# A change to a kernel

A Trainium2 kernel in raw Bass. Each change is traced through the code before it is run; then its result is given, and at the end why.

## The inputs

From the reference program:

~~~python
kernel_name = 'mk_flamingo_gated_d1_seqx_r4_4a5adc'
~~~

The reference program's inputs, by name, type and shape:

~~~text
x: float32 [32, 128, 1024]
ctx_4096: float32 [32, 128, 1024]
g_xattn: float32 [1]
g_ffn: float32 [1]
L0_xattn_Wq: float32 [1024, 1024]
L0_xattn_bq: float32 [1024]
L0_xattn_Wk: float32 [1024, 256]
L0_xattn_bk: float32 [256]
L0_xattn_Wv: float32 [1024, 256]
L0_xattn_bv: float32 [256]
L0_xattn_Wo: float32 [1024, 1024]
L0_xattn_bo: float32 [1024]
L0_ffn_weight: float32 [1024, 1024]
L0_ffn_bias: float32 [1024]
L0_ffn_lora_A: float32 [3, 16, 1024]
L0_ffn_lora_B: float32 [3, 1024, 16]
L0_ffn_lora_start_indices: int32 [4]
~~~

## The kernel

This version passes the check below. Parts that the changes do not touch are left out, as marked.

~~~python
from contextlib import ExitStack
import concourse.bass as bass
from concourse import mybir
F32 = mybir.dt.float32
F32R = mybir.dt.float32r
I32 = mybir.dt.int32
ALU = mybir.AluOpType
ACT = mybir.ActivationFunctionType
AX_X = mybir.AxisListType.X
P = 128
BATCHES = 32
EMBED = 1024
KC = EMBED // P
NUM_KV = 8
GROUPS = 4
DH = 32
KVD = NUM_KV * DH
HALF = EMBED // 2
UNITS = 8
SCALE = float(DH) ** -0.5
EPS = 1e-5
ADAPTERS = 3
RANK = 16
LR = ADAPTERS * RANK
LO_ROW = 64
STACK = LO_ROW + LR
DMA = 16
TERMS = 3
GROUP_MM = KC * TERMS
class Batch:
    def __init__(self, offset, pair=0):
        self.n = pair * 2 + offset if not isinstance(pair, int) else 2 * pair + offset
        self.par = offset % 2
        self.earlier = pair + offset // 2
        self.pair, self.offset = pair, offset
    def __add__(self, k):
        return Batch(self.offset + k, self.pair)
    def exists(self):
        return not isinstance(self.n, int) or 0 <= self.n < BATCHES
    def at(self, n):
        return isinstance(self.n, int) and self.n == n
def need(engine, semaphore, count):
    if not isinstance(count, int) or count > 0:
        engine.wait_ge(semaphore, count)
def unit_of(a, s):
    return (a, s) if s >= 0 else (a + (-1), s + UNITS)
def flat(t):
    return t.rearrange("p a b -> p (a b)") if len(t.shape) == 3 else t.rearrange("p a b c -> p (a b c)")
class Shared:
    def __init__(self, nc, ctx, x, at_dram):
        def sb(name, shape, dt=F32):
            return ctx.enter_context(nc.sbuf_tensor(name, shape, dt))
        def sem(name):
            return ctx.enter_context(nc.semaphore(name))
# ... lines 55 to 71 left out
        self.bank = [ctx.enter_context(nc.psum_tensor(f"bank{i}", [P, HALF], F32)) for i in range(8)]
        self.o_ps = self.bank[0:2]
        self.at_stored = [sem(f"at_stored{i}") for i in range(2)]
# ... lines 75 to 82 left out
    def wo_stage(self, w):
        return (self.raw_c + self.raw_x)[w % 4]
    def wo_part(self, w, t):
        k = 2 * (w % 4)
        return self.wos[w // 4][t][:, k:k + 2, :]
    def load_at(self, sp, b):
        need(sp, self.at_lo, b.n - 1)
        need(sp, self.at_stored[b.par], (b.earlier + 1) * DMA)
        sp.dma_start(self.raw_c[b.par][:, :], self.at_dram[b.n]).then_inc(self.at_loaded[b.par], DMA)
    def load_x_in(self, sp, b):
        need(sp, self.x1_ready, b.n * 2 - 2)
        sp.dma_start(self.raw_x[b.par][:, :], self.x[b.n]).then_inc(self.x_in_loaded[b.par], DMA)
    def high_at(self, act, b):
        need(act, self.at_loaded[b.par], (b.earlier + 1) * DMA)
        need(act, self.o_done, b.n * 2 - 2)
        self.nc.scalar.activation(flat(self.atT[b.par][0][:, :, :]), self.raw_c[b.par][:, :],
                                  ACT.Copy).then_inc(self.at_hi, 1)
    def low_at(self, engine, ops, b):
        need(engine, self.at_hi, b.n + 1)
        hi, lo = (flat(t[:, :, :]) for t in self.atT[b.par])
        ops.tensor_tensor(lo, self.raw_c[b.par][:, :], hi, ALU.subtract).then_inc(self.at_lo, 1)
    def bias_x(self, pool, b):
        need(pool, self.x_in_loaded[b.par], (b.earlier + 1) * DMA)
        t = self.raw_x[b.par][:, :]
        self.nc.gpsimd.tensor_tensor(t, t, self.bo_row[:, :], ALU.add).then_inc(self.x_biased, 1)
    def out_matmul(self, b, g, r):
        k, term = divmod(r, TERMS)
        return self.nc.tensor.matmul(self.o_ps[g][:, :], self.atT[b.par][term // 2][:, k, :],
                                     self.wos[g][term % 2][:, k, :], start=(r == 0), stop=(r == GROUP_MM - 1))
def attention_phase(nc, shared, x, x_t, ctx_in, g_xattn, g_ffn, wq, bq, wk, bk, wv, bv, wo, bo, starts, at_dram):
    with ExitStack() as ctx:
        def sb(name, shape, dt=F32):
            return ctx.enter_context(nc.sbuf_tensor(name, shape, dt))
        def sem(name):
            return ctx.enter_context(nc.semaphore(name))
# ... lines 118 to 123 left out
        moments_dram = nc.dram_tensor("moments", (BATCHES, P, 2), F32).ap()
# ... lines 125 to 161 left out
        at_stored = shared.at_stored
# ... lines 163 to 180 left out
        PARTS = {"c": 2, "x": 2, "q": 4, "k": 2}
        def count(kind, b, part):
            return b.n * PARTS[kind] + part + 1
        def context_slots(a, lows):
            return (0, 2) if a.at(-2) else (4, 5) if lows else (1, 4)
        X_SLOTS = (6, 7)
        CENTRE_SLOT, SCALE_SLOT = 0, 4
        def centre_slot(a):
            return SCALE_SLOT if a.at(-2) else 3 if a.at(-1) or a.at(0) else CENTRE_SLOT
        def stats_slot(a):
            return 6 if a.at(-2) else 5 if a.at(-1) else 2
        def raw_part(part):
            return slice(part * HALF, (part + 1) * HALF)
        def left_bank(kind, b, part):
            if kind == "q":
                return (qT_by_act, qT_by_dve)[part % 2], b.n * 2 + part // 2 + 1
            if kind == "p":
                return probsT_ready[part % 2], b.n * 4 + part // 2 + 1
            return (kD_by_act, kD_by_dve)[part], b.n + 1
        def fills(a):
            return [(None, None), (None, ("q", a, 2)), (None, ("q", a, 3)), (("k", a + 1, 0), None),
                    (None, ("k", a + 1, 1)), (None, ("q", a + 1, 0)),
                    (("q", a + 1, 1), None), (None, None)]
        def fill_in(a, s, late):
            if s < 0:
                a, s = a + (-1), s + UNITS
            f = fills(a)[s][late]
            return f if f is not None and f[1].exists() else None
        PLACES = [(s, step) for s in range(UNITS) for step in range(3) if step or s in (3, 6)]
        def turn_bank(s, step):
            return turn_ps[PLACES.index((s % UNITS, step)) % len(turn_ps)]
# ... lines 212 to 227 left out
        def group_of(a, m):
            i, r = divmod(m, GROUP_MM)
            return (a + 1, i + 1, r) if i < 2 else (a + 2, 0, r)
        def mm_bank(b, g):
            return mm_ps[(b.par + g) % 2]
        KV_STAGES = KC // 2
        STAGES = 3 * KV_STAGES
        SPLITS = {(-2, 0): [0], (-2, 1): [1], (-2, 2): [2], (-2, 3): [3], (-2, 5): [4], (-2, 6): [5],
# ... lines 236 to 238 left out
        def stage_count(w):
            return 2 * DMA + DMA * (w // 4)
        def stage_parts(w):
            k = 2 * (w % KV_STAGES)
            g = w // KV_STAGES
            hi, lo = (t[:, k:k + 2, :] if g == 0 else t[:, k:k + 2, (g - 1) * HALF:g * HALF]
                      for t in (wqs if g else wkv))
            return stage_tiles[w % 4].rearrange("p (k n) -> p k n", k=2), hi, lo
        def stages_in(a, s):
            return SPLITS.get((a.n, s), []) if isinstance(a.n, int) else []
        def twice(keys):
            return keys[:, :].rearrange("p (g d) -> p g d", d=DH).unsqueeze(2).broadcast_to(
                [P, NUM_KV, 2, DH])
        loop_pairs = 14
        before = [Batch(a) for a in (-2, -1, 0)]
        after = [Batch(a) for a in range(2 * loop_pairs + 1, BATCHES + 1)]
        def late_slot(a, s):
            return (a.n - 30) * UNITS + s if isinstance(a.n, int) and a.n >= 30 else None
        WO_HI, AT_HI, AT_LO, BIAS_X = (1, 2, 3, 4, 5, 6, 7, 8), (9, 11), (10, 12), (13, 14)
        BO_SLOT = BIAS_X[0] - 1
        OUT_MM, MM_PER_SLOT = 10, 6
        def split_in(a, s, behind):
            t = late_slot(a, s)
            return WO_HI.index(t - behind) if t is not None and t - behind in WO_HI else None
        def iterations(engine, body, first=before[1:]):
            for a in first:
                body(a)
            with engine.Fori(0, loop_pairs) as pair:
                body(Batch(1, pair))
                body(Batch(2, pair))
            for a in after:
                body(a)
        block = ctx.enter_context(nc.Block())
        @block.sync
        def _(sp):
# ... lines 274 to 277 left out
            def load_c(b):
                if b.exists():
                    need(sp, lo_ready["c"], (b + (-2)).n * 2 + 2)
                    sp.dma_start(c_raw[b.par][:, :], ctx_in[b.n]).then_inc(c_loaded[b.par], DMA)
            def load_xt(b):
                if b.exists():
                    need(sp, lo_ready["x"], (b + (-2)).n * 2 + 2)
                    sp.dma_start(xt_raw[b.par][:, :], x_t[b.n]).then_inc(xt_loaded[b.par], DMA)
            def load_x(b):
                if b.exists():
                    need(sp, stats_ready, b.n * 2)
                    sp.dma_start(x_nat[:, :], x[b.n]).then_inc(x_loaded, DMA)
            def store_moments(b):
                if b.exists():
                    need(sp, rstd_ready, b.n + 1)
                    sp.dma_start(moments_dram[b.n], mean_var[:, :]).then_inc(moments_stored, DMA)
            def spread_moments(b):
                if b.exists():
                    need(sp, moments_stored, (b.n + 1) * DMA)
                    sp.dma_start(moments[b.par][:, :, :],
                                 moments_dram[b.n].partition_broadcast(P)).then_inc(moments_loaded[b.par], DMA)
            def load_stage(w):
                if w >= 4:
                    sp.wait_ge(weight_lo, w - 3)
                tile = stage_tiles[w % 4]
                if w < KV_STAGES:
                    t = tile.rearrange("p (k n) -> p k n", k=2)
                    sp.dma_start(t[:, :, 0:KVD], wk_v[:, 2 * w:2 * w + 2, :]).then_inc(stage_loaded[w % 4], DMA)
                    sp.dma_start(t[:, :, KVD:], wv_v[:, 2 * w:2 * w + 2, :]).then_inc(stage_loaded[w % 4], DMA)
                else:
                    g, k = w // KV_STAGES - 1, 2 * (w % KV_STAGES)
                    sp.dma_start(tile.rearrange("p (k n) -> p k n", k=2),
                                 wq_v[:, k:k + 2, g * HALF:(g + 1) * HALF]).then_inc(stage_loaded[w % 4], DMA)
            def load_wo(w):
                k, cols = 2 * (w % 4), slice(w // 4 * HALF, (w // 4 + 1) * HALF)
                if w >= 4:
                    sp.wait_ge(shared.wo_lo, w - 3)
                sp.dma_start(shared.wo_stage(w)[:, :].rearrange("p (k n) -> p k n", k=2),
                             wo_v[:, k:k + 2, cols]).then_inc(shared.wo_loaded[w % 4], DMA)
# ... lines 317 to 342 left out
            def body(a):
                load_xt(a + 3)
                load_c(a + 3)
                load_x(a + 3)
                if a.at(30):
                    sp.wait_ge(lo_ready["c"], BATCHES * 2)
                    sp.wait_ge(lo_ready["x"], BATCHES * 2)
                    for w in range(4):
                        load_wo(w)
                if a.at(31):
                    sp.wait_ge(drained, 3 * BATCHES)
                    sp.dma_start(shared.bo_row[:, :], bo.partition_broadcast(P)).then_inc(bo_loaded, DMA)
                    for i in range(2):
                        sp.wait_ge(shared.wo_lo, 5 + i)
                        shared.load_at(sp, Batch(i))
                    for i in range(2):
                        sp.wait_ge(shared.wo_lo, 7 + i)
                        shared.load_x_in(sp, Batch(i))
                b = a + (-1)
                if b.exists():
                    need(sp, at_ready, b.n * 2 + 2)
                    sp.dma_start(at_dram[b.n], at_sb[b.par][:, :]).then_inc(at_stored[b.par], DMA)
                if a.at(30):
                    for w in range(4, KC):
                        load_wo(w)
                store_moments(a + 3)
                spread_moments(a + 3)
            iterations(sp, body)
        @block.tensor
        def _(pe):
            def bank_left(a, s, step):
                last = bank_before(a, s, step)
                if last is not None:
                    need(pe, *left_bank(*last))
# ... lines 377 to 394 left out
            def project(a, first, n):
                for m in range(first, first + n):
                    b, g, r = group_of(a, m)
                    if not b.exists():
                        continue
                    k, term = divmod(r, TERMS)
                    if r in (0, GROUP_MM // 2) and g < 2:
                        src = "x" if g else "c"
                        need(pe, lo_ready[src], count(src, b, int(r > 0)))
                    if r == 0:
                        need(pe, drained, b.n * 3 + g - 1)
                    if b.at(0) and r % (2 * TERMS) == 0:
                        pe.wait_ge(weight_lo, g * KV_STAGES + r // (2 * TERMS) + 1)
                    act_t = (xT if g else ctxT)[term // 2]
                    rhs = wqs[term % 2][:, k, (g - 1) * HALF:g * HALF] if g else wkv[term % 2][:, k, :]
# ... lines 410 to 430 left out
            def turn_probs(a, slot):
                b, s = unit_of(a, slot - 2)
                if not b.exists():
                    return
                need(pe, probs_ready, b.n * UNITS + s + 1)
                bank_left(a, slot, 1)
                for q in range(4):
                    mm = nc.tensor.transpose(turn_bank(slot, 1)[:, q * P:(q + 1) * P], probs[s % 4][:, q, :],
                                             ident[:, :])
                mm.then_inc(probs_turned, 1)
# ... lines 441 to 453 left out
            def first_out_projection(a, s):
# ... lines 455 to 458 left out
                for m in range(first, min(first + MM_PER_SLOT, 2 * GROUP_MM)):
# ... lines 460 to 462 left out
                    if m == 0:
                        pe.wait_ge(shared.at_lo, 1)
                        pe.wait_ge(drained, 3 * BATCHES)
                    mm = shared.out_matmul(Batch(0), g, r)
                    if r == GROUP_MM - 1:
                        mm.then_inc(shared.o_done, 1)
            def body(a):
                for s in range(UNITS):
                    scores(a, s)
                    if s % 2 == 0:
                        sum_values(*unit_of(a, s - 4))
                        sum_values(*unit_of(a, s - 3))
                    project(a, 9 * s, 5)
                    transposes(a, s, 0)
                    turn_probs(a, s)
                    project(a, 9 * s + 5, 4)
                    first_out_projection(a, s)
                    transposes(a, s, 1)
# ... lines 481 to 485 left out
        def _(act):
            def split_stage(w):
                src, hi, _ = stage_parts(w)
                act.wait_ge(stage_loaded[w % 4], stage_count(w))
                nc.scalar.activation(hi, src, ACT.Copy).then_inc(weight_hi, 1)
            def split_wo(w):
                act.wait_ge(shared.wo_loaded[w % 4], DMA * (w // 4 + 1))
                act.wait_ge(projected, 3 * BATCHES - 2 + w // 4)
                nc.scalar.activation(shared.wo_part(w, 0), shared.wo_stage(w)[:, :].rearrange("p (k n) -> p k n", k=2),
                                     ACT.Copy).then_inc(shared.wo_hi, 1)
            def take_turned(a, s, late):
# ... lines 497 to 499 left out
                kind, b, part = f
                if kind in "qk" and part % 2:
                    return
                need(act, turned[kind], count(*f))
                ps = turn_bank(s, 2 * late)
                if kind == "k":
                    if b.at(0):
                        act.wait_ge(kd_zeroed, 4)
                    need(act, scored, b.n * UNITS - UNITS)
# ... lines 509 to 514 left out
                elif kind == "q":
                    half = part // 2
                    need(act, scored, b.n * UNITS - UNITS + 4 * half + 2)
                    nc.scalar.activation(flat(qT[:, half, 0:4, :]), ps[:, :], ACT.Copy).then_inc(qT_by_act, 1)
            def x_highs(b, part):
                if not b.exists():
                    return
                need(act, xn_ready, b.n + 1)
                need(act, projected, b.n * 3)
                nc.scalar.activation(flat(xT[0][:, 4 * part:4 * part + 4, :]), xt_raw[b.par][:, raw_part(part)],
                                     ACT.Copy).then_inc(hi_ready["x"], 1)
            def context_highs(b, part):
                if not b.exists():
                    return
                need(act, c_loaded[b.par], (b.earlier + 1) * DMA)
                need(act, projected, b.n * 3 - 2)
                nc.scalar.activation(flat(ctxT[0][:, 4 * part:4 * part + 4, :]), c_raw[b.par][:, raw_part(part)],
                                     ACT.Copy).then_inc(hi_ready["c"], 1)
            def query_highs(b, half):
                if not b.exists():
                    return
                need(act, drained, b.n * 3 + half + 2)
                need(act, turned["q"], b.n * 4 - 2 + 2 * half)
                nc.scalar.activation(q_halves[:, half, :, 0, :],
                                     flat(q_sb[:, half:half + 1]).rearrange("p (q d) -> p q d", d=DH),
                                     ACT.Copy).then_inc(q_hi_ready, 1)
            def key_highs(b):
                if not b.exists():
                    return
                need(act, keys_drained, b.n + 1)
                need(act, turned["k"], b.n * 2)
                nc.scalar.activation(k_twice[0][:, :, :, :], twice(k_sb), ACT.Copy).then_inc(k_hi_ready, 1)
            def exponentials(b, s):
                if not b.exists():
                    return
                need(act, neg_max_ready, b.n * UNITS + s + 1)
                need(act, probs_turned, b.n * UNITS + s - 3)
                for q in range(4):
                    ins = nc.scalar.activation(probs[s % 4][:, q, :], score_ps[s % 2][:, q * P:(q + 1) * P],
                                               ACT.Exp, bias=neg_max[:, s, q:q + 1], scale=SCALE,
                                               accum_out=row_sum[:, s, q:q + 1])
                ins.then_inc(exp_done, 1)
            def copy_probsT(a, slot):
                b, s = unit_of(a, slot - 2)
                if not b.exists() or s % 2:
                    return
                need(act, probs_turned, b.n * UNITS + s + 1)
                need(act, values_summed, b.n * UNITS + s - 1)
                nc.scalar.activation(flat(probsT[0][:, :, :]), turn_bank(slot, 1)[:, :],
                                     ACT.Copy).then_inc(probsT_ready[0], 1)
            def body(a):
                for s in range(UNITS):
                    take_turned(a, s - 1, 1)
                    exponentials(a, s)
                    take_turned(a, s, 0)
                    copy_probsT(a, s)
                    if s in context_slots(a, False):
                        context_highs(a + 2, context_slots(a, False).index(s))
                    if s in X_SLOTS:
                        x_highs(a + 2, X_SLOTS.index(s))
                    if s == 1:
                        key_highs(a + 1)
                    if s == 4:
                        query_highs(a + 1, 0)
                    if s == 7:
                        query_highs(a + 1, 1)
                    for w in stages_in(a, s):
                        split_stage(w)
                    w = split_in(a, s, 0)
                    if w is not None:
                        split_wo(w)
                    if late_slot(a, s) in AT_HI:
                        act.wait_ge(projected, 3 * BATCHES)
                        shared.high_at(act, Batch(AT_HI.index(late_slot(a, s))))
            body(before[0])
# ... lines 590 to 594 left out
        def _(dve):
            def split_stage(w):
                src, hi, lo = stage_parts(w)
                dve.wait_ge(weight_hi, w + 1)
                nc.vector.tensor_tensor(lo, src, hi, ALU.subtract).then_inc(weight_lo, 1)
            def split_wo(w):
                dve.wait_ge(shared.wo_hi, w + 1)
                nc.vector.tensor_tensor(shared.wo_part(w, 1), shared.wo_stage(w)[:, :].rearrange("p (k n) -> p k n", k=2),
                                        shared.wo_part(w, 0), ALU.subtract).then_inc(shared.wo_lo, 1)
            def take_turned(a, s, late):
# ... lines 605 to 607 left out
                kind, b, part = f
                if kind in "qk" and part % 2 == 0:
                    return
                ps = turn_bank(s, 2 * late)
# ... lines 612 to 620 left out
                elif kind == "q":
                    half = part // 2
                    need(dve, turned["q"], count(*f))
                    need(dve, scored, b.n * UNITS - UNITS + 4 * half + 4)
                    nc.vector.tensor_copy(flat(qT[:, half, 4:8, :]), ps[:, :]).then_inc(qT_by_dve, 1)
            def x_lows(b, part):
                if not b.exists():
                    return
                need(dve, hi_ready["x"], count("x", b, part))
                hi, lo = (flat(t[:, 4 * part:4 * part + 4, :]) for t in xT)
                nc.vector.tensor_tensor(lo, xt_raw[b.par][:, raw_part(part)], hi,
                                        ALU.subtract).then_inc(lo_ready["x"], 1)
            def context_lows(b, part):
                if not b.exists():
                    return
                need(dve, hi_ready["c"], count("c", b, part))
                hi, lo = (flat(t[:, 4 * part:4 * part + 4, :]) for t in ctxT)
                nc.vector.tensor_tensor(lo, c_raw[b.par][:, raw_part(part)], hi,
                                        ALU.subtract).then_inc(lo_ready["c"], 1)
            def drain_keys(b):
                if not b.exists():
                    return
                need(dve, projected, b.n * 3 + 1)
                need(dve, k_lo_ready, b.n)
                nc.vector.tensor_tensor(k_sb[:, :], mm_bank(b, 0)[:, 0:KVD], bkv_row[:, 0:KVD],
                                        ALU.add).then_inc(keys_drained, 1)
            def drain(b, g):
# ... lines 648 to 654 left out
                else:
                    half = g - 1
                    if b.at(0):
                        dve.wait_ge(bq_loaded, DMA)
                    need(dve, q_lo_ready, b.n * 2 - 1 + half)
# ... lines 660 to 665 left out
            def maxima(b, s):
                if not b.exists():
                    return
                need(dve, scored, b.n * UNITS + s + 1)
                nc.vector.tensor_reduce(row_max[:, s, :], score_ps[s % 2][:, :].rearrange("p (q k) -> p q k", q=4),
                                        AX_X, ALU.max).then_inc(row_max_ready, 1)
                need(dve, row_max_ready, b.n * UNITS + s + 1)
                nc.vector.tensor_scalar(neg_max[:, s, :], row_max[:, s, :], -SCALE, None,
                                        ALU.mult).then_inc(neg_max_ready, 1)
            def inverse_sums(b, s):
                if not b.exists():
                    return
                need(dve, exp_done, b.n * UNITS + s + 1)
                nc.vector.reciprocal(inv_sum[:, s, :], row_sum[:, s, :]).then_inc(inv_ready, 1)
            def copy_probsT(a, slot):
                b, s = unit_of(a, slot - 2)
                if not b.exists() or s % 2 == 0:
                    return
                need(dve, probs_turned, b.n * UNITS + s + 1)
                need(dve, values_summed, b.n * UNITS + s - 1)
                nc.vector.tensor_copy(flat(probsT[1][:, :, :]), turn_bank(slot, 1)[:, :]).then_inc(probsT_ready[1], 1)
            def copy_at(b, s):
                half, j = divmod(s, GROUPS)
                if not b.exists() or j < GROUPS - 1:
                    return
                need(dve, values_summed, b.n * UNITS + s + 1)
                if half == 0:
                    need(dve, at_stored[b.par], b.earlier * DMA)
                nc.vector.tensor_copy(at_sb[b.par][:, half * HALF:(half + 1) * HALF],
                                      at_ps[:, :]).then_inc(at_ready, 1)
            def row_stats(b):
                if not b.exists():
                    return
                need(dve, x_loaded, (b.n + 1) * DMA)
                for h in range(2):
                    nc.vector.bn_stats(stats[:, h, :], x_nat[:, h * HALF:(h + 1) * HALF]).then_inc(stats_ready, 1)
            def variance(b):
                if not b.exists():
                    return
                nc.vector.bn_aggr(mean_var[:, :], flat(stats[:, :, :])).then_inc(mean_ready, 1)
                need(dve, mean_ready, b.n + 1)
                nc.vector.tensor_scalar(var_eps[:, :], mean_var[:, 1:2], EPS, None, ALU.add).then_inc(var_ready, 1)
            def before_variance(b):
                need(dve, stats_ready, b.n * 2 + 2)
                need(dve, moments_stored, b.n * DMA)
            def centre(b):
                if not b.exists():
                    return
                need(dve, xt_loaded[b.par], (b.earlier + 1) * DMA)
                need(dve, moments_loaded[b.par], (b.earlier + 1) * DMA)
                t = xt_raw[b.par][:, :].rearrange("p (k t) -> p k t", k=KC)
                mean = moments[b.par][:, :, 0].unsqueeze(1).broadcast_to([P, KC, P])
                nc.vector.tensor_tensor(t, t, mean, ALU.subtract).then_inc(x_centred, 1)
            def scale(b):
                if not b.exists():
                    return
                need(dve, x_centred, b.n + 1)
                t = xt_raw[b.par][:, :].rearrange("p (k t) -> p k t", k=KC)
                rstd = moments[b.par][:, :, 1].unsqueeze(1).broadcast_to([P, KC, P])
                nc.vector.tensor_tensor(t, t, rstd, ALU.mult).then_inc(xn_ready, 1)
            def body(a):
                for s in range(UNITS):
                    if s == stats_slot(a) + 1 and (a + 3).exists():
                        before_variance(a + 3)
                    maxima(a, s)
                    if s == 2:
                        drain(a + 1, 0)
                    take_turned(a, s - 1, 1)
                    inverse_sums(*unit_of(a, s - 1))
                    if s == stats_slot(a) + 1:
                        variance(a + 3)
                    copy_at(*unit_of(a, s - 3))
                    if s == 0:
                        drain_keys(a + 1)
                    if s == 6:
                        drain(a + 1, 2)
                    take_turned(a, s, 0)
                    copy_probsT(a, s)
                    if s == 3:
                        drain(a + 1, 1)
                    if s in context_slots(a, True):
                        context_lows(a + 2, context_slots(a, True).index(s))
                    if s == centre_slot(a):
                        centre(a + 2)
                    if s == SCALE_SLOT:
                        scale(a + 2)
                    if s in X_SLOTS:
                        x_lows(a + 2, X_SLOTS.index(s))
                    if s == stats_slot(a):
                        row_stats(a + 3)
                    for w in stages_in(a, s):
                        split_stage(w)
                    w = split_in(a, s, 1)
                    if w is not None:
                        split_wo(w)
                    if late_slot(a, s) == BO_SLOT:
                        dve.wait_ge(shared.gates_ready, 1)
                        dve.wait_ge(bo_loaded, DMA)
                        nc.vector.tensor_scalar(shared.bo_row[:, :], shared.bo_row[:, :], shared.tanhs[:, 0:1], None,
                                                ALU.mult).then_inc(shared.bo_scaled, 1)
                    if late_slot(a, s) in AT_LO:
                        shared.low_at(dve, nc.vector, Batch(AT_LO.index(late_slot(a, s))))
# ... lines 768 to 805 left out
        def _(pool):
            nc.gpsimd.iota(batch_i[:, :], pattern=[[1, BATCHES]], base=0, channel_multiplier=0).then_inc(batch_ready, 1)
            nc.gpsimd.iota(row_i[:, :], pattern=[[0, 1]], base=0, channel_multiplier=1).then_inc(batch_ready, 1)
            nc.gpsimd.memset(ident[:, :], 0.0).then_inc(ident_zeroed, 1)
# ... lines 810 to 816 left out
            def inverse_std(b):
                if not b.exists():
                    return
                need(pool, var_ready, b.n + 1)
                nc.gpsimd.tensor_tensor(mean_var[:, 1:2], var_eps[:, :], minus_half[:, :], ALU.pow).then_inc(rstd_ready, 1)
            def divide(b, s):
                if not b.exists():
                    return
                need(pool, inv_ready, b.n * UNITS + s + 1)
                nc.gpsimd.tensor_tensor(probs[s % 4][:, :, :], probs[s % 4][:, :, :],
                                        inv_sum[:, s, :].unsqueeze(2).broadcast_to([P, 4, P]),
                                        ALU.mult).then_inc(probs_ready, 1)
            def query_lows(b, half):
                if not b.exists():
                    return
                need(pool, q_hi_ready, b.n * 2 + half + 1)
                nc.gpsimd.tensor_tensor(q_halves[:, half, :, 1, :],
                                        flat(q_sb[:, half:half + 1]).rearrange("p (q d) -> p q d", d=DH),
                                        q_halves[:, half, :, 0, :], ALU.subtract).then_inc(q_lo_ready, 1)
            def key_lows(b):
                if not b.exists():
                    return
                need(pool, k_hi_ready, b.n + 1)
                nc.gpsimd.tensor_tensor(k_twice[1][:, :, :, :], twice(k_sb), k_twice[0][:, :, :, :],
                                        ALU.subtract).then_inc(k_lo_ready, 1)
            def body(a):
                for s in range(UNITS):
                    divide(*unit_of(a, s - 1))
                    if s == 2:
                        key_lows(a + 1)
                    if s == stats_slot(a) + 1:
                        inverse_std(a + 3)
                    if s == 4:
                        query_lows(a + 1, 0)
                    if s == 7:
                        query_lows(a + 1, 1)
                    t = late_slot(a, s)
                    if t in BIAS_X:
                        if t == BIAS_X[0]:
                            pool.wait_ge(shared.bo_scaled, 1)
                        shared.bias_x(pool, Batch(BIAS_X.index(t)))
# ... lines 858 to 860 left out
def ffn_phase(nc, shared, w_t, bias, lora_a_t, lora_b_t, out):
    with ExitStack() as ctx:
        def sb(name, shape, dt=F32):
            return ctx.enter_context(nc.sbuf_tensor(name, shape, dt))
        def sem(name):
            return ctx.enter_context(nc.semaphore(name))
        bank, o_ps = shared.bank, shared.o_ps
        f_ps, turn_ps, u_ps = bank[2:4], bank[4:6], bank[6:8]
        ident, minus_half, tanhs, x_in = shared.ident, shared.minus_half, shared.tanhs, shared.raw_x
        wf_right = [sb(f"wf_right_{t}", [P, KC, HALF], F32R) for t in ("hi", "lo")]
        wfs = [[t[:, :, HALF:EMBED] for t in shared.wide], [t[:, :, :] for t in wf_right]]
        lb_hi = sb("lb_hi", [STACK, EMBED], F32R)
        lb_lo = sb("lb_lo", [LR + 1, EMBED], F32R)
        la = sb("la", [P, KC, LR])
        x1 = [sb(f"x1_{i}", [P, EMBED]) for i in range(2)]
        x2T = [sb(f"x2T_{t}", [P, KC, P], F32R) for t in ("hi", "lo")]
        x2T_full = sb("x2T_full", [P, KC, P])
        out_sb = shared.result
        spare = sb("spare", [P, EMBED])
# ... lines 880 to 885 left out
        rstd = sb("rstd2", [P, 1])
        stage_loaded = [sem(f"wf_stage_loaded{i}") for i in range(4)]
        la_loaded = sem("la_loaded")
        lb_zeroed, lb_loaded, lb_hi_ready, lb_lo_ready = (sem(n) for n in ("lb_zeroed", "lb_loaded", "lb_hi_ready", "lb_lo_ready"))
        stack_set = sem("stack_set")
        weight_hi, weight_lo = sem("w_hi"), [sem("w_lo_by_dve"), sem("w_lo_by_pool")]
        o_done, x1_ready = shared.o_done, shared.x1_ready
        stats_ready, mean_ready, var_ready, rstd_ready, x2_ready = (
            sem(n) for n in ("stats_ready2", "mean_ready2", "var_ready2", "rstd_ready2", "x2_ready"))
        x2_turned, x2_hi, x2_full, x2_lo = sem("x2_turned"), sem("x2_hi"), sem("x2_full"), sem("x2_lo")
        u_done, u_odd_ready, u_ready, u_hi, u_lo = (
            sem(n) for n in ("u_done", "u_odd_ready", "u_ready", "u_hi", "u_lo"))
        f_done, out_ready = sem("f_done"), sem("out_ready")
        out_stored = [sem(f"out_stored{i}") for i in range(2)]
        stage_tiles = shared.raw_c + [out_sb[1], spare]
        lb_stage = flat(x2T_full[:, :, :])
        def stage(w):
            return stage_tiles[w % 4][:, :].rearrange("p (k n) -> p k n", k=2)
        def weight_part(w, t):
            k = 2 * (w % 4)
            return wfs[w // 4][t][:, k:k + 2, :]
        def wait_weight_lo(engine, w):
            engine.wait_ge(weight_lo[w % 2], w // 2 + 1)
        loop_pairs = 14
        after = [Batch(a) for a in range(2 * loop_pairs + 1, BATCHES)]
        def iterations(engine, body):
            body(Batch(0))
            with engine.Fori(0, loop_pairs) as pair:
                body(Batch(1, pair))
                body(Batch(2, pair))
            for i in after:
                body(i)
        block = ctx.enter_context(nc.Block())
        @block.sync
        def _(sp):
            w_v = w_t.rearrange("(k p) n -> p k n", p=P)
            def load_stage(w):
                k, cols = 2 * (w % 4), slice(w // 4 * HALF, (w // 4 + 1) * HALF)
                if w >= 4:
                    wait_weight_lo(sp, w - 4)
                sp.dma_start(stage(w), w_v[:, k:k + 2, cols]).then_inc(stage_loaded[w % 4], DMA)
            for w in range(2):
                load_stage(w)
            sp.dma_start(la[:, :, :], lora_a_t.rearrange("(k p) r -> p k r", p=P)).then_inc(la_loaded, DMA)
            for i in range(2):
                sp.wait_ge(shared.at_stored[i], DMA * (BATCHES // 2))
            sp.wait_ge(lb_zeroed, 1)
            sp.dma_start(lb_stage[0:LR, :], lora_b_t).then_inc(lb_loaded, DMA)
            sp.dma_start(lb_stage[LR:LR + 1, :], bias.unsqueeze(0)).then_inc(lb_loaded, DMA)
            sp.dma_start(lb_stage[LO_ROW:STACK, :], lora_b_t).then_inc(lb_loaded, DMA)
            for w in range(2, KC):
                load_stage(w)
            def body(i):
                if i.at(-1):
                    for w in (4, 5):
                        wait_weight_lo(sp, w)
                if (i + 3).exists():
                    shared.load_at(sp, i + 3)
                    shared.load_x_in(sp, i + 3)
                if i.exists():
                    need(sp, out_ready, i.n * 2 + 2)
                    sp.dma_start(out[i.n], out_sb[i.par][:, :]).then_inc(out_stored[i.par], DMA)
            body(Batch(-1))
            iterations(sp, body)
            for i in range(2):
                sp.wait_ge(out_stored[i], DMA * (BATCHES // 2))
        @block.tensor
        def _(pe):
            def out_projection(b, g):
                if not b.exists():
                    return
                need(pe, shared.at_lo, b.n + 1)
                need(pe, x1_ready, b.n * 2 + g - 1)
                for r in range(GROUP_MM):
                    mm = shared.out_matmul(b, g, r)
                mm.then_inc(o_done, 1)
            def feed_forward(b, g):
                if not b.exists():
                    return
                if b.at(0):
                    for w in (4 * g + 2, 4 * g + 3):
                        wait_weight_lo(pe, w)
                    pe.wait_ge(lb_lo_ready, 1)
                need(pe, x2_lo, b.n * 2 + 2)
                need(pe, out_ready, b.n * 2 + g - 1)
                for r in range(GROUP_MM):
                    k, term = divmod(r, TERMS)
                    nc.tensor.matmul(f_ps[g][:, :], x2T[term // 2][:, k, :], wfs[g][term % 2][:, k, :],
                                     start=(r == 0), stop=False)
                need(pe, u_lo, b.n + 1)
                cols = slice(g * HALF, (g + 1) * HALF)
                nc.tensor.matmul(f_ps[g][:, :], uT[:, :], lb_hi[:, cols], start=False, stop=False)
                nc.tensor.matmul(f_ps[g][:, :], uT[0:LR + 1, :], lb_lo[:, cols], start=False,
                                 stop=True).then_inc(f_done, 1)
            def turn_x2(b):
                if not b.exists():
                    return
                need(pe, x2_ready, b.n + 1)
                for f in range(2):
                    need(pe, x2_lo, b.n * 2 + f - 1)
                    need(pe, x2_full, b.n * 2 + f - 1)
                    for i in range(4):
                        k = 4 * f + i
                        mm = nc.tensor.transpose(turn_ps[f][:, i * P:(i + 1) * P],
                                                 out_sb[b.par][:, k * P:(k + 1) * P], ident[:, :])
                    mm.then_inc(x2_turned, 1)
            def lora_down(b):
                if not b.exists():
                    return
                if b.at(0):
                    pe.wait_ge(la_loaded, DMA)
                need(pe, x2_full, b.n * 2 + 2)
                need(pe, u_ready, b.n)
                for k in range(KC):
                    row = LO_ROW * (k % 2)
                    mm = nc.tensor.matmul(u_ps[k % 2][row:row + LR, 0:P], la[:, k, :], x2T_full[:, k, :],
                                          start=(k < 2), stop=(k >= KC - 2))
                mm.then_inc(u_done, 1)
            def body(i):
                if i.exists():
                    out_projection(i + 1, 1)
                lora_down(i)
                feed_forward(i, 0)
                feed_forward(i, 1)
                out_projection(i + 2, 0)
                turn_x2(i + 1)
            body(Batch(-1))
            iterations(pe, body)
        @block.scalar
        def _(act):
            def high_x2(b):
                if not b.exists():
                    return
                if b.at(0):
                    act.wait_ge(lb_lo_ready, 1)
                need(act, f_done, b.n * 2)
                need(act, u_done, b.n)
                for f in range(2):
                    need(act, x2_turned, b.n * 2 + f + 1)
                    part = slice(4 * f, 4 * f + 4)
                    nc.scalar.activation(x2T[0][:, part, :].rearrange("p k t -> p (k t)"), turn_ps[f][:, :],
                                         ACT.Copy).then_inc(x2_hi, 1)
                    nc.scalar.activation(x2T_full[:, part, :].rearrange("p k t -> p (k t)"), turn_ps[f][:, :],
                                         ACT.Copy).then_inc(x2_full, 1)
            def body(i):
                if (i + 2).exists():
                    shared.high_at(act, i + 2)
                high_x2(i + 1)
            def split_stage(w):
                act.wait_ge(stage_loaded[w % 4], DMA * (w // 4 + 1))
                nc.scalar.activation(weight_part(w, 0), stage(w), ACT.Copy).then_inc(weight_hi, 1)
            for w in range(4):
                split_stage(w)
            act.wait_ge(lb_loaded, 3 * DMA)
            nc.scalar.activation(lb_hi[:, :], lb_stage[0:STACK, :], ACT.Copy).then_inc(lb_hi_ready, 1)
            high_x2(Batch(0))
            for w in range(4, KC):
                split_stage(w)
            iterations(act, body)
        @block.vector
        def _(dve):
            def split_stage(w):
                dve.wait_ge(weight_hi, w + 1)
                nc.vector.tensor_tensor(weight_part(w, 1), stage(w), weight_part(w, 0),
                                        ALU.subtract).then_inc(weight_lo[0], 1)
            def attended(b, g):
                if not b.exists():
                    return
                cols = slice(g * HALF, (g + 1) * HALF)
                need(dve, o_done, b.n * 2 + g + 1)
                need(dve, shared.x_biased, b.n + 1)
                need(dve, out_ready, b.n * 2 - 2)
                nc.vector.scalar_tensor_tensor(out=x1[b.par][:, cols], in0=o_ps[g][:, :], scalar=tanhs[:, 0:1],
                                               in1=x_in[b.par][:, cols], op0=ALU.mult,
                                               op1=ALU.add).then_inc(x1_ready, 1)
            def norm(b):
                if not b.exists():
                    return
                for h in range(2):
                    need(dve, x1_ready, b.n * 2 + h + 1)
                    nc.vector.bn_stats(stats[:, h, :], x1[b.par][:, h * HALF:(h + 1) * HALF]).then_inc(stats_ready, 1)
                dve.wait_ge(shared.bo_scaled, 1)
                need(dve, stats_ready, b.n * 2 + 2)
                nc.vector.bn_aggr(mean_var[:, :], stats[:, :, :].rearrange("p h s -> p (h s)")).then_inc(mean_ready, 1)
                need(dve, mean_ready, b.n + 1)
                nc.vector.tensor_scalar(var_eps[:, :], mean_var[:, 1:2], EPS, None, ALU.add).then_inc(var_ready, 1)
                need(dve, rstd_ready, b.n + 1)
                need(dve, out_stored[b.par], b.earlier * DMA)
                nc.vector.tensor_scalar(out_sb[b.par][:, :], x1[b.par][:, :], mean_var[:, 0:1], rstd[:, 0:1],
                                        ALU.subtract, ALU.mult).then_inc(x2_ready, 1)
            def outputs(b, g):
                if not b.exists():
                    return
                cols = slice(g * HALF, (g + 1) * HALF)
                need(dve, f_done, b.n * 2 + g + 1)
                nc.vector.scalar_tensor_tensor(out=out_sb[b.par][:, cols], in0=f_ps[g][:, :], scalar=tanhs[:, 1:2],
                                               in1=x1[b.par][:, cols], op0=ALU.mult,
                                               op1=ALU.add).then_inc(out_ready, 1)
            def low_x2(b):
                if not b.exists():
                    return
                for f in range(2):
                    need(dve, x2_full, b.n * 2 + f + 1)
                    hi, lo = (t[:, 4 * f:4 * f + 4, :].rearrange("p k t -> p (k t)") for t in x2T)
                    nc.vector.tensor_tensor(lo, turn_ps[f][:, :], hi, ALU.subtract).then_inc(x2_lo, 1)
# ... lines 1091 to 1099 left out
                need(dve, u_ready, b.n + 1)
                need(dve, f_done, b.n * 2)
                nc.vector.tensor_copy(uT[0:LR, :], u_sb).then_inc(u_hi, 1)
                need(dve, u_hi, b.n + 1)
                nc.vector.tensor_tensor(uT[LO_ROW:STACK, :], u_sb, uT[0:LR, :], ALU.subtract).then_inc(u_lo, 1)
            def body(i):
                attended(i + 1, 1)
                split_u(i)
                norm(i + 1)
                outputs(i, 0)
                outputs(i, 1)
                attended(i + 2, 0)
                low_x2(i + 1)
            attended(Batch(0), 0)
            attended(Batch(0), 1)
            for i in range(2):
                dve.wait_ge(shared.at_stored[i], DMA * (BATCHES // 2))
            norm(Batch(0))
            nc.vector.tensor_scalar(uT[LO_ROW // 2:LO_ROW, :],
                                    shared.row_f[LO_ROW // 2:LO_ROW, 0:1].broadcast_to([LO_ROW // 2, P]), float(LR), None,
                                    ALU.is_equal).then_inc(stack_set, 1)
            for w in (0, 2):
                split_stage(w)
            dve.wait_ge(lb_hi_ready, 1)
            nc.vector.tensor_tensor(lb_lo[:, :], lb_stage[0:LR + 1, :], lb_hi[0:LR + 1, :],
                                    ALU.subtract).then_inc(lb_lo_ready, 1)
            attended(Batch(1), 0)
            low_x2(Batch(0))
            for w in (4, 6):
                split_stage(w)
            for w in (6, 7):
                wait_weight_lo(dve, w)
            iterations(dve, body)
        @block.gpsimd
        def _(pool):
            nc.gpsimd.memset(lb_stage, 0.0).then_inc(lb_zeroed, 1)
            def inverse_std(b):
                if not b.exists():
                    return
                need(pool, var_ready, b.n + 1)
                nc.gpsimd.tensor_tensor(rstd[:, :], var_eps[:, :], minus_half[:, :], ALU.pow).then_inc(rstd_ready, 1)
            def body(i):
                inverse_std(i + 1)
                if (i + 2).exists():
                    shared.low_at(pool, nc.gpsimd, i + 2)
                    shared.bias_x(pool, i + 2)
            def split_stage(w):
                pool.wait_ge(weight_hi, w + 1)
                nc.gpsimd.tensor_tensor(weight_part(w, 1), stage(w), weight_part(w, 0),
                                        ALU.subtract).then_inc(weight_lo[1], 1)
            inverse_std(Batch(0))
            for w in range(1, KC, 2):
                split_stage(w)
            iterations(pool, body)
def build_program(nc, x, x_t, ctx_in, g_xattn, g_ffn, wq, bq, wk, bk, wv, bv, wo, bo, w_t, bias, lora_a_t, lora_b_t,
                  starts, out):
    at_dram = nc.dram_tensor("attention_out", (BATCHES, P, EMBED), F32).ap()
    with ExitStack() as ctx:
        shared = Shared(nc, ctx, x, at_dram)
        attention_phase(nc, shared, x, x_t, ctx_in, g_xattn, g_ffn, wq, bq, wk, bk, wv, bv, wo, bo, starts, at_dram)
        ffn_phase(nc, shared, w_t, bias, lora_a_t, lora_b_t, out)
def kernel(x, ctx_4096, g_xattn, g_ffn, L0_xattn_Wq, L0_xattn_bq, L0_xattn_Wk, L0_xattn_bk, L0_xattn_Wv,
# ... lines 1162 to 1178 left out
    for name, a in (("ctx", ctx_4096), ("x_t", x)):
        ins[name] = np.asarray(a).reshape(BATCHES, P, KC, P).transpose(0, 3, 2, 1).reshape(BATCHES, P, EMBED)
    arrays, args = {}, []
    for name, a in ins.items():
        a = np.ascontiguousarray(a)
        arrays[f"in_{name}"] = a
        args.append(nc.dram_tensor(f"in_{name}", a.shape, mybir.dt.from_np(a.dtype), kind="ExternalInput").ap())
    args.append(nc.dram_tensor("out_x", (BATCHES, P, EMBED), F32, kind="ExternalOutput").ap())
# ... lines 1187 to 1190 left out
~~~

## The check

Each version is built for the chip and then run in the instruction-level simulator with its race detector on. The run must end, and the outputs must be finite and agree with the reference within bounds. A version can fail by a data race, a semaphore race, a deadlock, NaN or inf, wrong values, a read of memory that it has not written, or a refusal by the build. The simulator fills memory that was never written with NaN and refuses most reads of bytes that still belong to an earlier tile. The race detector takes semaphore waits and drains, with what follows from them, as order. Queue order serves between TensorE's matmuls and transposes, except in the row-tile case below; on another engine it does not order a compute instruction's write after an earlier compute instruction's read, whatever the distance. It also counts as data races, when nothing orders them, two engines on one PSUM bank and 32-partition quadrant, reads included; two matmuls from different row tiles of one tiling mode into one bank and quadrant; and two Pool instructions in which different Q7 cores both read or both write the same 16 partitions, the cores being counted from each operand's start partition. A wait on an engine's compute instruction covers its earlier compute instructions. Most reads of SBUF or PSUM bytes last written under another tensor's name are refused, padding included.

## Change 1, to the kernel above

~~~diff
--- before.py
+++ after.py
@@ -898,7 +898,7 @@
         f_done, out_ready = sem("f_done"), sem("out_ready")
         out_stored = [sem(f"out_stored{i}") for i in range(2)]
         stage_tiles = shared.raw_c + [out_sb[1], spare]
-        lb_stage = flat(x2T_full[:, :, :])
+        lb_stage = x1[1][:, :]
         def stage(w):
             return stage_tiles[w % 4][:, :].rearrange("p (k n) -> p k n", k=2)
         def weight_part(w, t):
@@ -924,16 +924,15 @@
                 if w >= 4:
                     wait_weight_lo(sp, w - 4)
                 sp.dma_start(stage(w), w_v[:, k:k + 2, cols]).then_inc(stage_loaded[w % 4], DMA)
-            for w in range(2):
+            for w in (0, 1, 3):
                 load_stage(w)
             sp.dma_start(la[:, :, :], lora_a_t.rearrange("(k p) r -> p k r", p=P)).then_inc(la_loaded, DMA)
-            for i in range(2):
-                sp.wait_ge(shared.at_stored[i], DMA * (BATCHES // 2))
             sp.wait_ge(lb_zeroed, 1)
             sp.dma_start(lb_stage[0:LR, :], lora_b_t).then_inc(lb_loaded, DMA)
             sp.dma_start(lb_stage[LR:LR + 1, :], bias.unsqueeze(0)).then_inc(lb_loaded, DMA)
             sp.dma_start(lb_stage[LO_ROW:STACK, :], lora_b_t).then_inc(lb_loaded, DMA)
-            for w in range(2, KC):
+            sp.wait_ge(shared.at_stored[1], DMA * (BATCHES // 2))
+            for w in (2, 4, 5, 6, 7):
                 load_stage(w)
             def body(i):
                 if i.at(-1):
@@ -962,16 +961,16 @@
             def feed_forward(b, g):
                 if not b.exists():
                     return
-                if b.at(0):
-                    for w in (4 * g + 2, 4 * g + 3):
-                        wait_weight_lo(pe, w)
-                    pe.wait_ge(lb_lo_ready, 1)
                 need(pe, x2_lo, b.n * 2 + 2)
                 need(pe, out_ready, b.n * 2 + g - 1)
                 for r in range(GROUP_MM):
                     k, term = divmod(r, TERMS)
+                    if b.at(0) and r % (2 * TERMS) == 0:
+                        wait_weight_lo(pe, g * KC // 2 + r // (2 * TERMS))
                     nc.tensor.matmul(f_ps[g][:, :], x2T[term // 2][:, k, :], wfs[g][term % 2][:, k, :],
                                      start=(r == 0), stop=False)
+                if b.at(0):
+                    pe.wait_ge(lb_lo_ready, 1)
                 need(pe, u_lo, b.n + 1)
                 cols = slice(g * HALF, (g + 1) * HALF)
                 nc.tensor.matmul(f_ps[g][:, :], uT[:, :], lb_hi[:, cols], start=False, stop=False)
@@ -1016,8 +1015,6 @@
             def high_x2(b):
                 if not b.exists():
                     return
-                if b.at(0):
-                    act.wait_ge(lb_lo_ready, 1)
                 need(act, f_done, b.n * 2)
                 need(act, u_done, b.n)
                 for f in range(2):
@@ -1034,11 +1031,13 @@
             def split_stage(w):
                 act.wait_ge(stage_loaded[w % 4], DMA * (w // 4 + 1))
                 nc.scalar.activation(weight_part(w, 0), stage(w), ACT.Copy).then_inc(weight_hi, 1)
-            for w in range(4):
+            for w in range(2):
+                split_stage(w)
+            high_x2(Batch(0))
+            for w in range(2, 4):
                 split_stage(w)
             act.wait_ge(lb_loaded, 3 * DMA)
             nc.scalar.activation(lb_hi[:, :], lb_stage[0:STACK, :], ACT.Copy).then_inc(lb_hi_ready, 1)
-            high_x2(Batch(0))
             for w in range(4, KC):
                 split_stage(w)
             iterations(act, body)
@@ -1069,6 +1068,9 @@
                 nc.vector.bn_aggr(mean_var[:, :], stats[:, :, :].rearrange("p h s -> p (h s)")).then_inc(mean_ready, 1)
                 need(dve, mean_ready, b.n + 1)
                 nc.vector.tensor_scalar(var_eps[:, :], mean_var[:, 1:2], EPS, None, ALU.add).then_inc(var_ready, 1)
+                if b.at(0):
+                    for i in range(2):
+                        dve.wait_ge(shared.at_stored[i], DMA * (BATCHES // 2))
                 need(dve, rstd_ready, b.n + 1)
                 need(dve, out_stored[b.par], b.earlier * DMA)
                 nc.vector.tensor_scalar(out_sb[b.par][:, :], x1[b.par][:, :], mean_var[:, 0:1], rstd[:, 0:1],
@@ -1112,19 +1114,18 @@
                 low_x2(i + 1)
             attended(Batch(0), 0)
             attended(Batch(0), 1)
-            for i in range(2):
-                dve.wait_ge(shared.at_stored[i], DMA * (BATCHES // 2))
             norm(Batch(0))
             nc.vector.tensor_scalar(uT[LO_ROW // 2:LO_ROW, :],
                                     shared.row_f[LO_ROW // 2:LO_ROW, 0:1].broadcast_to([LO_ROW // 2, P]), float(LR), None,
                                     ALU.is_equal).then_inc(stack_set, 1)
-            for w in (0, 2):
-                split_stage(w)
+            split_stage(0)
+            low_x2(Batch(0))
+            split_stage(2)
             dve.wait_ge(lb_hi_ready, 1)
             nc.vector.tensor_tensor(lb_lo[:, :], lb_stage[0:LR + 1, :], lb_hi[0:LR + 1, :],
                                     ALU.subtract).then_inc(lb_lo_ready, 1)
+            dve.wait_ge(lb_lo_ready, 1)
             attended(Batch(1), 0)
-            low_x2(Batch(0))
             for w in (4, 6):
                 split_stage(w)
             for w in (6, 7):
~~~

### Trace

1. Hunks in order.
 - `lb_stage` moves from `x2T_full` to `x1[1][:, :]`, F32 [128, 1024].
 - SP issues stages 0, 1, 3, then `la`. It drops both `at_stored` waits, issues the three lb loads, waits `at_stored[1]`, then loads 2, 4, 5, 6, 7.
 - PE waits per weight chunk in `feed_forward` for batch 0, and `lb_lo_ready` moves after the 24 matmuls.
 - ACT `high_x2` loses its `lb_lo_ready` wait.
 - ACT order becomes splits 0, 1, `high_x2(0)`, splits 2, 3, `lb_hi`, splits 4..7.
 - DVE `norm(0)` takes the `at_stored` waits after `var_eps`, and the waits in front of it go.
 - DVE order becomes `split_stage(0)`, `low_x2(0)`, `split_stage(2)`, lb_lo, a self wait, `attended(1,0)`, splits 4, 6.

2. New home of lb_stage. `x1` is created before the new line and is F32, so `x1[1][:, :]` is a 2-D access like the flattened one. Pool's `nc.gpsimd.memset(lb_stage, 0.0)` writes all 128 rows. SP waits `lb_zeroed` 1, then DMAs write rows 0:48, 48:49 and 64:112, which are disjoint. ACT waits `lb_loaded` 48, the full sum of three, and reads rows 0:112. Rows 49:64 hold the memset zeros. Every byte is written under the name `x1_1` before the read.

3. Does anyone overwrite x1[1] too early? Its first other writer is `attended(Batch(1), 0)`, columns 0:512. ACT's read is covered by `dve.wait_ge(lb_hi_ready, 1)`. DVE's own lb_lo read is an earlier read on the same engine, which queue order does not cover, and `dve.wait_ge(lb_lo_ready, 1)` closes it. The memset and the DMAs come before through lb_zeroed, lb_loaded and lb_hi_ready. `attended(1,1)` in body(0) follows the same waits. `norm(0)` and `attended(0,*)` use x1[0] only.

4. `x2T_full` loses its memset. Are all its bytes written before `lora_down(0)`? `high_x2(0)` writes parts 0:4 and 4:8, and PE waits `x2_full` 2. The dropped `lb_lo_ready` wait protected lb bytes in that buffer, and none are there now.

5. The at_stored waits. The left-out lines hide where `at_sb` is allocated. The printed lines fit `shared.result`: stage 2 is `out_sb[1]`, and `norm` writes `out_sb[0]`, the two places that keep a wait. Stage 2 waits `at_stored[1]` at 256, all 16 odd stores. The first `out_sb[0]` write is norm's final tensor_scalar, now behind both waits. Stage 3 writes `spare` and the memset writes `x1[1]`, both without this wait. Whether either overlaps `at_sb` depends on unseen allocation, but the earlier code already wrote `x2T_full`, `la` and `x1[0]` with no such wait. No printed line shows an overlap.

6. What else hung on the DVE wait? bn_stats, bn_aggr and var_eps for batch 0 now run before it, as does Pool's write to `rstd`. Their operands are `x1[0]` and small statistics tiles; none is an at buffer in the printed lines. `load_at` still has its own wait, `(b.earlier + 1) * DMA`, so at_dram reads remain ordered.

7. Stage slots by hand. Load 4 waits weight_lo[0] 1 (split 0 on DVE), load 5 weight_lo[1] 1 (split 1 on Pool), load 6 weight_lo[0] 2, load 7 weight_lo[1] 2. Each lo split ran after its hi through `weight_hi >= w+1`, so both readers of the slot are done. ACT still increments weight_hi in order 0..7, the order in which it issues the splits, and stage 3 being loaded before 2 does no harm, because each split waits on its own `stage_loaded[w % 4]`, 16 then 32. At the end, SP body(-1) waits for 4 and 5 before refilling raw_c, and DVE waits for 6 and 7 before `norm(1)` touches out_sb[1].

8. Weight waits on PE. `g * KC // 2` is 0 or 4; r = 0, 6, 12, 18 give w = 4g..4g+3. Matmuls r = 6j..6j+5 use k = 2j, 2j+1, exactly `weight_part(4g+j)`. For w=0 the wait is weight_lo[0] 1; w=3, weight_lo[1] 2; w=7, weight_lo[1] 4. DVE increments in order 0, 2, 4, 6 and Pool 1, 3, 5, 7. No chunk is read unguarded. lb_hi and lb_lo are read only after `pe.wait_ge(lb_lo_ready, 1)`, present for both g.

9. Can high_x2(0) in front of split 2 close a cycle? ACT needs x2_turned 1 and 2. PE body(-1) does out_projection(1,0), needing at_lo 2 (attention phase) and x1_ready 1 (`attended(0,0)`), then turn_x2(0), needing x2_ready 1. DVE norm(0) needs x1_ready 2, bo_scaled, `rstd_ready` 1 and the stores already issued in the attention phase. Pool does the memset, then inverse_std(0), before any split. None of these wait on weights or lb, so ACT proceeds.

10. The DVE tail. `split_stage(0)` needs weight_hi 1, issued before high_x2. `low_x2(0)` needs x2_full 1 and 2. `split_stage(2)` needs weight_hi 3, which needs load 2; SP gets there after lb_zeroed and at_stored[1]. lb_lo needs lb_hi, after ACT split 3, whose stage was loaded early. `attended(1,0)` needs o_done 3, given by PE before the turn. Splits 4 and 6 need weight_hi 5 and 7, whose loads need splits 0, 1, 2, 3, all earlier. Pool split 1 needs weight_hi 2 and split 3 needs 4. The chain is acyclic.

11. PE in body(0): out_projection(1,1) needs x1_ready 2; lora_down(0) needs la and x2_full 2; then the weights. u_lo 1 comes from DVE body(0) after attended(1,1) at o_done 4, which PE has already produced. `split_u` is partly left out and unchanged.

12. PSUM banks. turn_ps[f] is written by PE, read by ACT after x2_turned f+1, and read by DVE after `x2_full` f+1, following both ACT copies. While DVE reads f=0, ACT is on the other bank. turn_x2(1) waits x2_lo and x2_full at 1, then 2. The Trainium skill's PSUM page makes same-bank, same-quadrant access by two engines a collision; these waits keep the engines apart. x2T gets its next hi write only after f_done 2 and u_done 1.

13. Weighing. No fault came out of the printed lines. The riskiest new access is `attended(1,0)` writing x1[1] over the lb staging bytes, closed by `dve.wait_ge(lb_hi_ready, 1)` and `dve.wait_ge(lb_lo_ready, 1)`. What stays open is the unseen placement of `at_sb` against `spare` and x1[1]. The forecast is that the version should pass.

Verdict before the run: it passes the check (chance of passing: 88 in 100).

### Result

The version passed the check.

## Why change 1 passed

A near version deadlocked:

~~~text
DeadlockException: Deadlock detected!
simulate(): machine quiescent with 47 timeline(s) still parked — deadlock:
  core 0 I-3797: parked on SemWait { wait: SyncWait { sync_type: semaphore, id: 189, ant_name: Some("w_lo_by_dve"), wait_mode: sem_ge_imm, wait_value: Some(2), wait_reg: None }, receive_overhead_ns: 0 }
  core 0 I-3956: parked on SemWait { wait: SyncWait { sync_type: semaphore, id: 198, ant_name: Some("x2_full"), wait_mode: sem_ge_imm, wait_value: Some(2), wait_reg: None }, receive_overhead_ns: 29 }
[cut]
~~~

From that version to this one:

~~~diff
--- before.py
+++ after.py
@@ -1016,6 +1016,4 @@
                 if not b.exists():
                     return
-                if b.at(0):
-                    act.wait_ge(lb_lo_ready, 1)
                 need(act, f_done, b.n * 2)
                 need(act, u_done, b.n)
~~~

The easiest break was the new ACT order. `high_x2(Batch(0))` now stands before `split_stage(2)`, `split_stage(3)` and the instruction that increments `lb_hi_ready`. It may therefore wait on nothing that these later ACT instructions produce.

This version has no `act.wait_ge(lb_lo_ready, 1)` in `high_x2`. What remains for batch 0 is `x2_turned`, which follows from `turn_x2(0)` and `norm(Batch(0))`, neither needing weights or lb. The old wait protected lb bytes staged in `x2T_full`. With `lb_stage = x1[1][:, :]` nothing there needs it.

The near version kept the wait. ACT then waits for DVE's lb_lo, which waits for `lb_hi_ready` from a later ACT instruction. DVE also stands earlier, in `low_x2(Batch(0))`, wanting `x2_full`. The message shows `x2_full` at 2, likely PE in `lora_down(0)`, and `w_lo_by_dve` at 2, likely SP at load 6, which needs DVE's `split_stage(2)`. Both are consequences; ACT's own park is not in the part printed. The rule comes from the code: an engine cannot pass a wait whose increment depends on its own later instruction.

The moved bytes in `x1[1]` stay safe by `dve.wait_ge(lb_hi_ready, 1)` and `dve.wait_ge(lb_lo_ready, 1)` before `attended(Batch(1), 0)`. Removing these is not run.

The trace in hindsight. The forecast was right. Step 9 decided it, asking whether `high_x2(0)` before split 2 closes a cycle; step 4 gave the reason the removed wait was no longer needed.

Step 10 is false in "whose loads need splits 0, 1, 2, 3": loads 4 and 6 stand behind low splits 0, 1 and 2. Only load 7 waits for low split 3, through `weight_lo[1]` at 2.

Step 5 rested on left-out allocation of `at_sb`. The pass settles in the simulator that no unordered overlap with `spare` or `x1[1]` was reported; it settles nothing about the chip.

To carry over. When a block is moved earlier on one engine's queue, check every wait inside it for an increment that depends, through other engines, on an instruction now behind it. When a staging buffer moves, check which of those waits guarded only its old place.
